# A change to a kernel

A Trainium2 kernel in raw Bass. Each change is traced through the code before it is run; then its result is given, and at the end why.

## The inputs

From the reference program:

~~~python
kernel_name = 'mk_adj_resnorm_d2_adj_r2_12f4eb'
_drawn_inputs = setup_inputs
def setup_inputs(seed: int=0):
    np.random.seed(seed)
    _w = jnp.asarray
    def _rec_inputs():
        import jax
        import jax.numpy as jnp
        _gk = jax.random.key(seed)
        x = -0.0002928 + 1 * jax.random.normal(jax.random.fold_in(_gk, 1), (16, 512, 256), jnp.float32)
        _w = (1.0 + jnp.arange(512, dtype=jnp.float32)) ** (-0.5)
        _w = _w / _w.mean()
        _pij = jnp.clip(0.0078125 * _w[:, None] * _w[None, :], 0.0, 1.0)
        _a = jax.random.uniform(jax.random.fold_in(_gk, 2), (16, 512, 512)) < _pij
        _a = jnp.logical_or(_a, jnp.eye(512, dtype=bool))
        _af = _a.astype(jnp.float32)
        _af = _af * jax.random.uniform(jax.random.fold_in(_gk, 3), (16, 512, 512), jnp.float32, 0.05, 1)
        adj = _af
        return (x, adj)
    x, adj = _rec_inputs()
    def _L0_gnn_setup():
        import jax, jax.numpy as jnp
        import numpy as np
        N = 4096
        F = 256
        C = 256
        key = jax.random.key(seed)
        k1, k2, k3 = jax.random.split(key, 3)
        X = jax.random.normal(k1, (1, N, F), dtype=jnp.float32)
        A = jax.random.uniform(k2, (1, N, N), dtype=jnp.float32)
        kernel = jax.random.normal(k3, (F, C), dtype=jnp.float32) * (1.0 / np.sqrt(F))
        bias = jnp.zeros((C,), dtype=jnp.float32)
        return {'X': X, 'A': A, 'kernel': kernel, 'bias': bias}
    _L0_gnn_all = _L0_gnn_setup()
    _L0_gnn_in = {k: v for k, v in _L0_gnn_all.items() if k in ('kernel', 'bias')}
    del _L0_gnn_all
    def _L1_gnn_setup():
        import jax, jax.numpy as jnp
        import numpy as np
        B, N, DIN, DOUT, K = (4, 1024, 256, 256, 3)
        key = jax.random.key(seed)
        ks = jax.random.split(key, 8)
        X = jax.random.normal(ks[0], (B, N, DIN), dtype=jnp.float32)
        A = jax.random.uniform(ks[1], (B, N, N), dtype=jnp.float32)
        Wv = jax.random.normal(ks[2], (DIN, DOUT), dtype=jnp.float32) * 0.02
        bv = jax.random.normal(ks[3], (DOUT,), dtype=jnp.float32) * 0.02
        aw = jax.random.normal(ks[4], (2 * DOUT, 1), dtype=jnp.float32) * 0.05
        ab = jax.random.normal(ks[5], (1,), dtype=jnp.float32) * 0.05
        Wk = jax.random.normal(ks[6], (K, DIN, DOUT), dtype=jnp.float32) * 0.02
        bk = jax.random.normal(ks[7], (K, DOUT), dtype=jnp.float32) * 0.02
        return {'X': X, 'A': A, 'Wv': Wv, 'bv': bv, 'aw': aw, 'ab': ab, 'Wk': Wk, 'bk': bk}
    _L1_gnn_all = _L1_gnn_setup()
    _L1_gnn_in = {k: v for k, v in _L1_gnn_all.items() if k in ('Wv', 'bv', 'aw', 'ab', 'Wk', 'bk')}
    del _L1_gnn_all
    return {'x': x, 'adj': adj, 'L0_gnn_kernel': _L0_gnn_in['kernel'], 'L0_gnn_bias': _L0_gnn_in['bias'], 'L1_gnn_Wv': _L1_gnn_in['Wv'], 'L1_gnn_bv': _L1_gnn_in['bv'], 'L1_gnn_aw': _L1_gnn_in['aw'], 'L1_gnn_ab': _L1_gnn_in['ab'], 'L1_gnn_Wk': _L1_gnn_in['Wk'], 'L1_gnn_bk': _L1_gnn_in['bk']}
def setup_inputs(seed=0):
    import zlib
    import numpy as np
    out = dict(_drawn_inputs(seed))
    spreads = {'L0_gnn_bias': (0.0, 0.1)}
    factors = {'L1_gnn_Wv': 2.96, 'L1_gnn_bv': 8.0, 'L1_gnn_aw': 3.019}
    for name, (base, spread) in spreads.items():
        noise = np.random.default_rng([zlib.crc32(name.encode()), seed]).standard_normal(out[name].shape)
        drawn = base * np.exp(spread * noise) if base else spread * noise
        out[name] = jnp.asarray(drawn.astype(out[name].dtype))
    for name, factor in factors.items():
        out[name] = (out[name] * factor).astype(out[name].dtype)
    return out
~~~

## The kernel

This version passes the check below. Parts that the changes do not touch are left out, as marked.

~~~python
from contextlib import ExitStack
import concourse.bass as bass
from concourse import mybir
F32 = mybir.dt.float32
F32R = mybir.dt.float32r
ALU = mybir.AluOpType
ACT = mybir.ActivationFunctionType
AX_X = mybir.AxisListType.X
P = 128
SLOPE = 0.2
NORM_EPS = 1e-5
SUM_EPS = 1e-12
def graph_layers(nc, x, adj, adj_t, kern, bias, wv, bv, aw, ab, wk, bk, out):
    G, N, F = x.shape
    NB = N // P
# ... lines 16 to 23 left out
    out_rows = out.rearrange("g (b p) f -> (g b) p f", p=P)
    def graph_of(rows, t):
        return rows[bass.ds(t, NB), :, :].rearrange("b p f -> p b f")
    with ExitStack() as ctx:
        def sb(name, shape, dt=F32):
            return ctx.enter_context(nc.sbuf_tensor(name, shape, dt))
        def sem(name):
            return ctx.enter_context(nc.semaphore(name))
        agg_ps = [ctx.enter_context(nc.psum_tensor(f"agg_ps{f}", [P, N], F32)) for f in range(FB)]
        ring = [ctx.enter_context(nc.psum_tensor(f"ring{i}", [P, 512], F32)) for i in range(NB)]
        turn_ps = [ctx.enter_context(nc.psum_tensor(f"turn_ps{f}", [P, N], F32)) for f in range(FB)]
        target_ps = turn_ps[0]
        def spare_ps(i):
            return agg_ps[i // 2][:, (i % 2) * F:(i % 2 + 1) * F]
        w2s_hi, w2s_lo = sb("w2s_hi", [P, FB, NE], F32R), sb("w2s_lo", [P, FB, NE], F32R)
        w1_hi, w1_lo = sb("w1_hi", [P, FB, F], F32R), sb("w1_lo", [P, FB, F], F32R)
        w0_hi, w0_lo = sb("w0_hi", [P, FB, F], F32R), sb("w0_lo", [P, FB, F], F32R)
        kern_hi, kern_lo = sb("kern_hi", [P, FB, F], F32R), sb("kern_lo", [P, FB, F], F32R)
        bias0 = sb("bias0", [P, F])
        bias1 = sb("bias1", [P, F])
# ... lines 44 to 46 left out
        minus_half = sb("minus_half", [P, NB])
        a_t = [sb(f"a_t{k}", [P, NB, N]) for k in range(2)]
        a_nat = sb("a_nat", [P, NB, N])
        xin = [sb(f"xin{k}", [P, NB, F]) for k in range(2)]
        ah_hi, ah_lo = sb("ah_hi", [P, NB, N], F32R), sb("ah_lo", [P, NB, N], F32R)
        diag = sb("diag", [P, NB, P])
        deg = sb("deg", [P, NB])
        deg1 = sb("deg1", [P, NB])
        dh = [sb(f"dh{k}", [P, NB]) for k in range(2)]
        xd_hi, xd_lo = sb("xd_hi", [P, NB, F], F32R), sb("xd_lo", [P, NB, F], F32R)
        y_hi, y_lo = sb("y_hi", [P, FB, N], F32R), sb("y_lo", [P, FB, N], F32R)
        h0 = sb("h0", [P, NB, F])
        r0 = sb("r0", [P, NB, F])
        x1 = [sb(f"x1_{k}", [P, NB, F]) for k in range(2)]
        x1t_hi, x1t_lo = sb("x1t_hi", [P, FB, N], F32R), sb("x1t_lo", [P, FB, N], F32R)
# ... lines 62 to 64 left out
        u0 = sb("u0", [P, NB, F])
        u1 = sb("u1", [P, NB, F])
        v2_hi, v2_lo = sb("v2_hi", [P, NB, NE], F32R), sb("v2_lo", [P, NB, F], F32R)
        exp_a = sb("exp_a", [P, NB, N])
        exp_b = sb("exp_b", [P, NB, N])
        s_hi, s_lo = sb("s_hi", [P, NB, N], F32R), sb("s_lo", [P, NB, N], F32R)
        row_sum = sb("row_sum", [P, NB])
        row_inv = sb("row_inv", [P, NB])
# ... lines 73 to 79 stand in the diff
        var_eps = [sb(f"var_eps{k}", [P, NB]) for k in range(2)]
        rstd = [sb(f"rstd{k}", [P, NB]) for k in range(2)]
        shift = [sb(f"shift{k}", [P, NB]) for k in range(2)]
        pace = sb("pace", [P, 1])
# ... lines 84 to 89 left out
        bv_rep = exp_b[:, 3, 0:F]
        dots = exp_b[:, 3, F:2 * F]
        bk_rep = h1[:, 0:3, :]
# ... lines 93 to 99 left out
        ld_nat = sem("ld_nat")
        out_free = sem("out_free")
# ... lines 102 to 113 left out
        sv1_done = sem("sv1_done")
# ... lines 115 to 119 left out
        u1_done = sem("u1_done")
        u0_done = sem("u0_done")
        x1_done = sem("x1_done")
        exp_done = sem("exp_done")
# ... lines 124 to 129 stand in the diff
        r0_done = sem("r0_done")
        stat0_done = sem("stat0_done")
        agr0_done = sem("agr0_done")
        eps0_done = sem("eps0_done")
        shift0_done = sem("shift0_done")
# ... lines 135 to 140 left out
        sum_done = sem("sum_done")
        inv_done = sem("inv_done")
        v1_done = sem("v1_done")
        v1_lo_done = sem("v1_lo_done")
        h1_done = sem("h1_done")
        r1_done = sem("r1_done")
        stat1_done = sem("stat1_done")
        agr1_done = sem("agr1_done")
        eps1_done = sem("eps1_done")
        shift1_done = sem("shift1_done")
        deg_done = sem("deg_done")
        deg1_done = sem("deg1_done")
        dh_done = sem("dh_done")
        diag_done = sem("diag_done")
        s_done = sem("s_done")
        low_done = sem("low_done")
        ah_lo_done = sem("ah_lo_done")
        u0_bias_done = sem("u0_bias_done")
        rstd0_done = sem("rstd0_done")
        rstd1_done = sem("rstd1_done")
# ... lines 161 to 164 left out
        def diagonal(tensor, width):
            full = tensor[:, 0, 0:P]
            return bass.AP(full.tensor, full.offset, [list(full.ap[0]), [width + P, NB], [1, P]])
# ... lines 168 to 170 left out
        def _(sp):
            def load_x(t, k):
                sp.dma_start(xin[k][:, :, :], graph_of(x_rows, t)).then_inc(ld_x[k], 16)
            def load_nat(t):
                sp.dma_start(a_nat[:, :, :], graph_of(adj_rows, t)).then_inc(ld_nat, 16)
            def load_at_block(t, k, j):
                sp.dma_start(a_t[k][:, j, :], adj_t_rows[bass.ds(t + j, 1), :, :].rearrange("b p f -> p (b f)"))\
# ... lines 178 to 181 left out
            def store(t):
                sp.wait_ge(out_done, t + 4)
                sp.dma_start(graph_of(out_rows, t), y_out[:, :, :]).then_inc(out_free, 16)
            def ahead(t, k):
                sp.wait_ge(x1_done, t + 4)
                load_x(t + 8, k)
                sp.wait_ge(deg_done, t + 8)
                load_nat(t + 8)
                for j in range(NB):
                    sp.wait_ge(s_done, t + j + 1)
                    load_at_block(t + 8, k, j)
            def load_weights(dst, w, landed):
                sp.dma_start(dst, w.rearrange("(f p) n -> p f n", p=P)).then_inc(landed, 16)
# ... lines 195 to 199 left out
            load_weights(w2s_raw[:, :, 0:F], wk[2], ld_w)
            load_weights(w1_raw, wk[1], ld_w)
            load_weights(w0_raw, wk[0], ld_w)
            sp.wait_ge(deg_done, 4)
# ... lines 204 to 206 left out
            ahead(0, 0)
            with sp.Fori(4, 4 * (G - 4) - 3, 8) as t0:
                for half in range(2):
                    t = t0 + 4 * half
# ... lines 211 to 219 stand in the diff
                for n, (l_hi, l_lo, r_hi, r_lo) in enumerate(terms):
                    pe.matmul(dst[:, 0:r_hi.shape[-1]], l_hi, r_hi, start=(start and n == 0), stop=False)
                    pe.matmul(dst[:, 0:r_lo.shape[-1]], l_hi, r_lo, start=False, stop=False)
                    last = pe.matmul(dst[:, 0:r_hi.shape[-1]], l_lo, r_hi, start=False,
                                     stop=(stop and n == len(terms) - 1))
                return last
            def aggregate(t, between=None, early=False):
                pe.wait_ge(ah_lo_done, t + 4)
                pe.wait_ge(xd_lo_done, t + 4)
                for f in range(FB):
                    if not early:
                        pe.wait_ge(u0_done, t - 8 + FS * (f + 1))
                    cols = slice(f * P, (f + 1) * P)
                    terms = [(xd_hi[:, j, cols], xd_lo[:, j, cols], ah_hi[:, j, :], ah_lo[:, j, :])
                             for j in range(NB)]
                    if f == 0:
                        three_passes(agg_ps[f], terms[:1], stop=False)
                        if between:
                            between()
                        last = three_passes(agg_ps[f], terms[1:], start=False)
                    else:
                        last = three_passes(agg_ps[f], terms)
                    last.then_inc(agg_done, FS)
            def times_kernel(t, first=False):
                pe.wait_ge(y_lo_done, t + 4)
                for i in range(NB):
                    if not first:
                        pe.wait_ge(u1_done, t - 4 + i + 1)
                    rows = slice(i * P, (i + 1) * P)
                    three_passes(ring[i], [(y_hi[:, f, rows], y_lo[:, f, rows], kern_hi[:, f, :], kern_lo[:, f, :])
                                           for f in range(FB)]).then_inc(kern_done, 1)
            def turn_x1(t, k, first=False):
                pe.wait_ge(x1_done, t + 4)
                for f in range(FB):
                    if not first:
                        pe.wait_ge(exp_done if f == 0 else x1t_lo_done, t)
                    for i in range(NB):
                        last = pe.transpose(turn_ps[f][:, i * P:(i + 1) * P], x1[k][:, i, f * P:(f + 1) * P],
                                            ident[:, :])
                    last.then_inc(turn_done, FS)
            def x1_rows(f, i):
                rows = slice(i * P, (i + 1) * P)
                return x1t_hi[:, f, rows], x1t_lo[:, f, rows]
            def times_w2(t, first=False):
                pe.wait_ge(x1t_lo_done, t + 4)
                for i in range(NB):
                    pe.wait_ge(h0_done if first else h1_done, (t + 4 if first else t) - 4 + i + 1)
                    three_passes(ring[i], [(*x1_rows(f, i), w2s_hi[:, f, :], w2s_lo[:, f, :]) for f in range(FB)])\
                        .then_inc(u2_done, 1)
            def times_w1(t):
                for i in range(NB):
                    pe.wait_ge(v2_lo_done, t + i + 1)
                    three_passes(ring[i], [(*x1_rows(f, i), w1_hi[:, f, :], w1_lo[:, f, :]) for f in range(FB)])\
                        .then_inc(uw1_done, 1)
            def times_w0(t, last=False):
                pe.wait_ge(y_lo_done, t + 4 if last else t + 8)
                for i in range(NB):
                    three_passes(spare_ps(i), [(*x1_rows(f, i), w0_hi[:, f, :], w0_lo[:, f, :]) for f in range(FB)])\
                        .then_inc(uw0_done, 1)
            def spread_targets(t):
                pe.wait_ge(score_done, t + 4)
                for i in range(NB):
                    last = pe.transpose(target_ps[:, i * P:(i + 1) * P],
                                        score[:, i, 1:2].to_broadcast([P, P]), ident[:, :])
                last.then_inc(target_done, 4)
            def times_s_v2(t):
                for i in range(NB):
                    pe.wait_ge(h0_done, t + 4 + i + 1)
                    rows = slice(i * P, (i + 1) * P)
                    for j in range(NB):
                        if i == 0:
                            pe.wait_ge(s_lo_done, t + j + 1)
                        done = three_passes(ring[i], [(s_hi[:, j, rows], s_lo[:, j, rows], v2_hi[:, j, :],
                                                       v2_lo[:, j, :])], start=(j == 0), stop=(j == NB - 1))
                    done.then_inc(sv2_done, 1)
            def times_s_v2_by_source(t):
                for j in range(NB):
                    pe.wait_ge(s_lo_done, t + j + 1)
                    for i in range(NB):
                        if j == 0:
                            pe.wait_ge(u1_done, t + i + 1)
                        rows = slice(i * P, (i + 1) * P)
                        done = three_passes(ring[i], [(s_hi[:, j, rows], s_lo[:, j, rows], v2_hi[:, j, :], v2_lo[:, j, :])],
# ... lines 303 to 320 stand in the diff
                if last:
                    times_w0(t, last)
                    times_s_v2_by_source(t)
# ... lines 324 to 339 stand in the diff
                for half in range(2):
                    graph(t0 + 4 * half, 1 - half)
            graph(4 * (G - 1), 1, last=True)
        @block.scalar
        def _(act):
            def high_adj(t, k, first=False):
                act.wait_ge(ld_at[k], loaded_at(k, t))
# ... lines 347 to 355 stand in the diff
                act.wait_ge(ld_x[k], loaded(k, t))
                act.wait_ge(dh_done, t + 4)
                if not first:
                    act.wait_ge(agg_done, t)
                for i in range(NB):
                    act.activation(xd_hi[:, i, :], xin[k][:, i, :], ACT.Copy, scale=dh[k][:, i:i + 1])\
# ... lines 362 to 369 left out
            def high_v2(t):
                for i in range(NB):
                    act.wait_ge(score_done, t + i + 1)
                    act.activation(v2_hi[:, i, 0:F], ring[i][:, 0:F], ACT.Copy).then_inc(v2_hi_done, 1)
            def take_u1(t, i):
                act.wait_ge(uw1_done, t + i + 1)
                act.activation(u1[:, i, :], ring[i][:, 0:F], ACT.Copy).then_inc(u1_done, 1)
# ... lines 377 to 379 left out
            def norm_x1(t, k, i):
                if i == 0:
                    act.wait_ge(shift0_done, t + 4)
                act.activation(x1[k][:, i, :], r0[:, i, :], ACT.Identity, scale=rstd[0][:, i:i + 1],
                               bias=shift[0][:, i:i + 1]).then_inc(x1_done, 1)
            def exps(t, j):
# ... lines 386 to 389 left out
                act.activation(exp_b[:, j, :], target_ps[:, :], ACT.Exp, bias=sj_slope[:, j:j + 1], scale=SLOPE)\
                   .then_inc(exp_done, 1)
            def high_s(t, j):
                act.wait_ge(s_done, t + j + 1)
                act.activation(s_hi[:, j, :], exp_b[:, j, :], ACT.Copy).then_inc(s_hi_done, 1)
# ... lines 395 to 406 stand in the diff
                for j in range(NB - 1):
                    exps(t, j)
                if not last:
                    high_y(t + 4, 0)
# ... lines 411 to 419 stand in the diff
                high_s(t, 3)
                take_u1(t, 3)
                if ahead:
                    row_sums(t + 8)
# ... lines 424 to 426 left out
                if not last:
                    norm_x1(t + 4, 1 - k, 0)
                high_v1(t, 2, 1)
                if not last:
                    norm_x1(t + 4, 1 - k, 1)
                high_v1(t, 3, 1)
                take_u0(t, 0)
                if not last:
                    norm_x1(t + 4, 1 - k, 2)
                take_u0(t, 1)
                if not last:
                    norm_x1(t + 4, 1 - k, 3)
# ... lines 439 to 450 stand in the diff
            high_xd(0, 0, first=True)
            high_y(0, 0)
            row_sums(4)
# ... lines 454 to 461 stand in the diff
                for half in range(2):
                    graph(t0 + 4 * half, 1 - half)
# ... lines 464 to 471 stand in the diff
                for i in range(first_block, first_block + 2):
                    dve.wait_ge(xd_hi_done, t + i + 1)
                    dve.scalar_tensor_tensor(xd_lo[:, i, :], xin[k][:, i, :], dh[k][:, i:i + 1],
                                             xd_hi[:, i, :].bitcast(F32), ALU.mult, ALU.subtract)\
                       .then_inc(xd_lo_done, 1)
            def low_y(t, f):
                dve.wait_ge(y_hi_done, t + FS * (f + 1))
                dve.tensor_tensor(y_lo[:, f, :], agg_ps[f][:, :], y_hi[:, f, :].bitcast(F32), ALU.subtract)\
                   .then_inc(y_lo_done, FS)
            def layer0_out(t, k, i):
                dve.wait_ge(kern_done, t + i + 1)
                dve.scalar_tensor_tensor(h0[:, i, :], ring[i][:, 0:F], dh[k][:, i:i + 1], bias0[:, :],
                                         ALU.mult, ALU.add).then_inc(h0_done, 1)
            def residual0(t, k, i):
                dve.wait_ge(h0_done, t + i + 1)
                dve.scalar_tensor_tensor(r0[:, i, :], h0[:, i, :], 0.0, xin[k][:, i, :],
                                         ALU.max, ALU.add).then_inc(r0_done, 1)
# ... lines 489 to 503 stand in the diff
                    dve.tensor_tensor(x1t_lo[:, f, :], turn_ps[f][:, :], x1t_hi[:, f, :].bitcast(F32), ALU.subtract)\
                       .then_inc(x1t_lo_done, FS)
            def take_v2(t):
                for s in range(NB + 1):
                    if s == NB:
                        source_scores(t)
                    if s < NB:
                        dve.wait_ge(u2_done, t + s + 1)
                        dve.tensor_copy(score[:, s, :], ring[s][:, S_J:S_I + 1]).then_inc(score_done, 1)
                    if s >= 1:
                        i = s - 1
                        dve.wait_ge(v2_hi_done, t + i + 1)
                        dve.tensor_tensor(v2_lo[:, i, :], ring[i][:, 0:F], v2_hi[:, i, 0:F].bitcast(F32),
                                          ALU.subtract).then_inc(v2_lo_done, 1)
            def source_scores(t):
                dve.wait_ge(score_done, t + 4)
                dve.tensor_scalar(sj[:, :], score[:, :, 0], score_bias[:, 0:1], None, ALU.add).then_inc(sj_done, 2)
                dve.tensor_scalar(sj_slope[:, :], score[:, :, 0], score_bias[:, 0:1], SLOPE, ALU.add, ALU.mult)\
# ... lines 522 to 525 left out
            def low_s(t, j):
                dve.wait_ge(s_hi_done, t + j + 1)
                dve.tensor_tensor(s_lo[:, j, :], exp_b[:, j, :], s_hi[:, j, :].bitcast(F32), ALU.subtract)\
                   .then_inc(s_lo_done, 1)
            def sum_rows(t, i):
# ... lines 531 to 539 stand in the diff
                                         ALU.mult, ALU.add).then_inc(v1_done, 1)
            def low_v1(t, i, n):
                dve.wait_ge(v1_hi_done, t + i + n)
                dve.tensor_tensor(v1_lo[:, i:i + n, :], v1[:, i:i + n, :], v1_hi[:, i:i + n, :].bitcast(F32),
                                  ALU.subtract).then_inc(v1_lo_done, n)
            def make_h1(t, i):
                dve.wait_ge(sv1_done, t + i + 1)
# ... lines 547 to 579 stand in the diff
                larger_exp(t, 3)
# ... lines 581 to 590 stand in the diff
                    layer0_out(t + 4, 1 - k, 0)
                low_s(t, 3)
                if not last:
# ... lines 594 to 601 left out
                    sum_rows(t, 0)
                    residual0(t + 4, 1 - k, 3)
                    invert_rows(t, 0)
                    layer0_stats(t + 4, 2)
                    make_v1(t, 0)
                    layer0_stats(t + 4, 3)
                    sum_rows(t, 1)
                    moments(t + 4, 0, stat0_done, agr0_done)
# ... lines 610 to 654 stand in the diff
            dve.tensor_copy(ah_hi[:, :, :], a_t[0][:, :, :]).then_inc(ah_hi_done, 4)
# ... lines 656 to 663 stand in the diff
            dve.wait_ge(diag_done, 4)
            dve.tensor_tensor(diagonal(ah_lo, N), diag[:, :, :], diagonal(ah_hi, N).bitcast(F32), ALU.subtract)\
               .then_inc(ah_lo_done, 4)
# ... lines 667 to 671 left out
            dve.tensor_tensor(kern_lo[:, :, :], kern_raw, kern_hi[:, :, :].bitcast(F32), ALU.subtract)\
# ... lines 673 to 675 left out
            done = 1
            for c in range(2):
                for f in range(FB):
                    dve.tensor_tensor_reduce(dots, wv_raw[:, f, :], aw_rep[:, c, :], 1.0, 0.0, ALU.mult, ALU.add,
                                             w2s_raw[:, f, F + c:F + c + 1]).then_inc(set_dve, 1)
                    done += 1
                    dve.wait_ge(set_dve, done)
                dve.tensor_tensor_reduce(dots, bv_rep, aw_rep[:, c, :], 1.0, 0.0, ALU.mult, ALU.add,
                                         bv_dot[:, c:c + 1]).then_inc(set_dve, 1)
                done += 1
                dve.wait_ge(set_dve, done)
            dve.scalar_tensor_tensor(score_bias[:, :], bv_dot[:, 0:1], ab_rep[:, :], bv_dot[:, 1:2],
                                     ALU.add, ALU.add)
            low_y(0, 0)
            dve.tensor_tensor(bias1[:, :], bk_rep[:, 0, :], bk_rep[:, 1, :], ALU.add)
# ... lines 691 to 693 left out
            done += 1
            low_y(0, 1)
            for s in range(NB + 2):
                if s < NB:
                    layer0_out(0, 0, s)
                if 1 <= s <= NB:
                    residual0(0, 0, s - 1)
                if s >= 2:
# ... lines 702 to 710 stand in the diff
                split = dve.tensor_tensor(lo[:, :, :], raw, hi[:, :, :].bitcast(F32), ALU.subtract)
            split.then_inc(weights_ready, 1)
            low_x1t(0)
            dve.wait_ge(weights_ready, 1)
            graph(0, 0, first=True)
            with dve.Fori(4, 4 * (G - 4) - 3, 8) as t0:
                for half in range(2):
                    graph(t0 + 4 * half, 1 - half)
# ... lines 719 to 727 stand in the diff
                if j == 0:
                    pool.wait_ge(ld_at[k], loaded_at(k, t))
                pool.wait_ge(max_done, t + j + 1)
                pool.tensor_tensor(exp_b[:, j, :], a_t[k][:, j, :], exp_a[:, j, :], ALU.mult).then_inc(s_done, 1)
            def degrees(t, k):
                pool.wait_ge(deg_done, t + 4)
                pool.tensor_tensor(deg1[:, :], deg[:, :], ones4[:, :], ALU.add).then_inc(deg1_done, 4)
                pool.wait_ge(deg1_done, t + 4)
                pool.tensor_tensor(dh[k][:, :], deg1[:, :], minus_half[:, :], ALU.pow).then_inc(dh_done, 4)
            def add_identity(t, k):
                pool.wait_ge(ld_at[k], loaded_at(k, t))
                pool.wait_ge(ah_lo_done, t)
                pool.tensor_tensor(diag[:, :, :], diagonal(a_t[k], N), on_diagonal, ALU.add).then_inc(diag_done, 2)
            def high_diagonal(t, k):
                pool.wait_ge(ah_hi_done, t + 4)
                pool.tensor_tensor(diagonal(ah_hi, N), diagonal(a_t[k], N), on_diagonal, ALU.add)\
                    .then_inc(diag_done, 2)
            def low_adj(t, k, j):
                if j == 0:
# ... lines 747 to 763 stand in the diff
                if not first:
                    root(t - 4, 1, eps1_done, rstd1_done)
                if ahead:
                    degrees(t + 8, k)
# ... lines 768 to 779 stand in the diff
            pool.wait_ge(const_ready, 3)
            pool.affine_select(out=ident[:, :], in_=ident[:, :], compare_op=ALU.not_equal, fill=1.0, base=0,
                               pattern=[[-1, P]], channel_multiplier=1).then_inc(const_ready, 1)
            pool.wait_ge(const_ready, 4)
            pool.memset(y_out[:, 0, 0:1], 0.0).then_inc(out_free, 16)
# ... lines 785 to 787 left out
            high_diagonal(4, 1)
            low_adj(4, 1, 0)
            low_adj(4, 1, 1)
# ... lines 791 to 796 stand in the diff
                for half in range(2):
                    graph(t0 + 4 * half, 1 - half)
# ... lines 799 to 805 stand in the diff
    import numpy as _np
    import concourse.bacc as _bacc
    from concourse import mybir as _mybir
# ... lines 809 to 823 left out
~~~

## The check

Each version is built for the chip and then run in the instruction-level simulator with its race detector on. The run must end, and the outputs must be finite and agree with the reference within bounds. A version can fail by a data race, a semaphore race, a deadlock, NaN or inf, wrong values, a read of memory that it has not written, or a refusal by the build. The simulator fills memory that was never written with NaN and refuses most reads of bytes that still belong to an earlier tile.

## Change 1, to the kernel above

~~~diff
--- before.py
+++ after.py
@@ -73,7 +73,7 @@
         v1 = sb("v1", [P, NB, F])
         v1_hi, v1_lo = sb("v1_hi", [P, NB, F], F32R), sb("v1_lo", [P, NB, F], F32R)
         h1 = sb("h1", [P, NB, F])
-        r1 = sb("r1", [P, NB, F])
+        r1 = [sb(f"r1_{k}", [P, NB, F]) for k in range(2)]
         y_out = sb("y_out", [P, NB, F])
         stats = [sb(f"stats{k}", [P, NB, 6]) for k in range(2)]
         mean_var = [sb(f"mean_var{k}", [P, NB, 2]) for k in range(2)]
@@ -124,6 +124,7 @@
         s_hi_done = sem("s_hi_done")
         v1_hi_done = sem("v1_hi_done")
         out_done = sem("out_done")
+        last_out_done = sem("last_out_done")
         xd_lo_done = sem("xd_lo_done")
         y_lo_done = sem("y_lo_done")
         h0_done = sem("h0_done")
@@ -211,9 +212,14 @@
                     ahead(t, 1 - half)
                     store(t - 4)
             ahead(4 * (G - 3), 1)
-            for g in range(G - 4, G):
+            for g in range(G - 4, G - 1):
                 store(4 * g)
-            sp.wait_ge(out_free, 16 * (G + 1))
+            for half in range(2):
+                blocks = slice(2 * half, 2 * half + 2)
+                sp.wait_ge(out_done, 4 * (G - 1) + half + 1)
+                sp.wait_ge(last_out_done, half + 1)
+                sp.dma_start(graph_of(out_rows, 4 * (G - 1))[:, blocks, :], y_out[:, blocks, :]).then_inc(out_free, 16)
+            sp.wait_ge(out_free, 16 * (G + 2))
         @block.tensor
         def _(pe):
             def three_passes(dst, terms, start=True, stop=True):
@@ -303,18 +309,19 @@
                                             start=(j == 0), stop=(j == NB - 1))
                         if j == NB - 1:
                             done.then_inc(sv2_done, 1)
-            def times_s_v1(t, i, last=False):
-                if i == 0:
-                    pe.wait_ge(v1_lo_done, t + 4)
+            def times_s_v1(t, i, sources=range(NB)):
+                pe.wait_ge(v1_lo_done, t + 4 if NB - 1 in sources else t + 1)
                 rows = slice(i * P, (i + 1) * P)
-                three_passes(ring[i], [(s_hi[:, j, rows], s_lo[:, j, rows], v1_hi[:, j, :], v1_lo[:, j, :])
-                                       for j in range(NB)]).then_inc(sv1_done, 1)
+                done = three_passes(ring[i], [(s_hi[:, j, rows], s_lo[:, j, rows], v1_hi[:, j, :], v1_lo[:, j, :])
+                                              for j in sources], start=0 in sources, stop=NB - 1 in sources)
+                if NB - 1 in sources:
+                    done.then_inc(sv1_done, 1)
             def graph(t, k, first=False, last=False):
                 times_w2(t, first)
-                if first or last:
+                if last:
                     spread_targets(t)
                 else:
-                    aggregate(t + 4, between=lambda: spread_targets(t))
+                    aggregate(t + 4, between=lambda: spread_targets(t), early=first)
                 times_w1(t)
                 if not last:
                     times_kernel(t + 4)
@@ -324,16 +331,18 @@
                 else:
                     times_s_v2(t)
                     times_w0(t)
-                for i in range(NB):
-                    times_s_v1(t, i, last)
+                if last:
+                    for i in range(NB):
+                        times_s_v1(t, i, sources=[0])
+                for i in range(NB):
+                    times_s_v1(t, i, range(1 if last else 0, NB))
                     if i == 1 and not last:
                         turn_x1(t + 4, 1 - k)
             pe.wait_ge(const_ready, 4)
             aggregate(0, early=True)
             pe.wait_ge(kernel_ready, 1)
             times_kernel(0, first=True)
-            pe.wait_ge(y_lo_done, 4)
-            aggregate(4, between=lambda: turn_x1(0, 0, first=True), early=True)
+            turn_x1(0, 0, first=True)
             pe.wait_ge(weights_ready, 1)
             graph(0, 0, first=True)
             with pe.Fori(4, 4 * (G - 2) - 3, 8) as t0:
@@ -347,9 +356,9 @@
                 if not first:
                     act.wait_ge(agg_done, t)
                 act.activation(ah_hi[:, :, :], a_t[k][:, :, :], ACT.Copy).then_inc(ah_hi_done, 4)
-            def row_sums(t):
+            def row_sums(t, blocks=NB):
                 act.wait_ge(ld_nat, t * 4 + 16)
-                for i in range(NB):
+                for i in range(blocks):
                     act.activation(a_nat[:, i, :], a_nat[:, i, :], ACT.Copy, accum_out=deg[:, i:i + 1])\
                        .then_inc(deg_done, 1)
             def high_xd(t, k, first=False):
@@ -395,12 +404,12 @@
             def high_v1(t, i, n):
                 act.wait_ge(v1_done, t + i + n)
                 act.activation(v1_hi[:, i:i + n, :], v1[:, i:i + n, :], ACT.Copy).then_inc(v1_hi_done, n)
-            def norm_out(t, first_block):
+            def norm_out(t, k, first_block, n=2):
+                act.wait_ge(shift1_done, t + (first_block + 2 if n == 1 else 4))
                 if first_block == 0:
-                    act.wait_ge(shift1_done, t + 4)
                     act.wait_ge(out_free, t * 4 + 16)
-                for i in range(first_block, first_block + 2):
-                    act.activation(y_out[:, i, :], r1[:, i, :], ACT.Identity, scale=rstd[1][:, i:i + 1],
+                for i in range(first_block, first_block + n):
+                    act.activation(y_out[:, i, :], r1[k][:, i, :], ACT.Identity, scale=rstd[1][:, i:i + 1],
                                    bias=shift[1][:, i:i + 1]).then_inc(out_done, 1)
             def graph(t, k, first=False, last=False, ahead=True):
                 high_v2(t)
@@ -411,9 +420,9 @@
                 exps(t, NB - 1)
                 if not last:
                     high_y(t + 4, 1)
+                take_u1(t, 0)
                 high_s(t, 0)
                 high_s(t, 1)
-                take_u1(t, 0)
                 take_u1(t, 1)
                 high_s(t, 2)
                 take_u1(t, 2)
@@ -439,12 +448,12 @@
                 take_u0(t, 2)
                 take_u0(t, 3)
                 if not first:
-                    norm_out(t - 4, 0)
+                    norm_out(t - 4, 1 - k, 0)
                 if not last:
                     high_x1t(t + 4)
                 if not first:
-                    norm_out(t - 4, 2)
-            row_sums(0)
+                    norm_out(t - 4, 1 - k, 2)
+            row_sums(0, blocks=2)
             for dst, src in ((aw_rep[:, 0, :], aw[0:F, 0]), (aw_rep[:, 1, :], aw[F:2 * F, 0]), (bv_rep, bv),
                              (bk_rep, bk), (bias0[:, :], bias), (ab_rep[:, :], ab)):
                 act.dma_start(dst, src.partition_broadcast(P)).then_inc(ld_rep, 16)
@@ -454,8 +463,8 @@
             high_y(0, 1)
             high_adj(4, 1)
             high_xd(4, 1)
-            for i in range(NB):
-                norm_x1(0, 0, i)
+            norm_x1(0, 0, 0)
+            norm_x1(0, 0, 1)
             high_x1t(0)
             graph(0, 0, first=True)
             with act.Fori(4, 4 * (G - 4) - 3, 8) as t0:
@@ -464,8 +473,8 @@
             graph(4 * (G - 3), 1)
             graph(4 * (G - 2), 0, ahead=False)
             graph(4 * (G - 1), 1, last=True, ahead=False)
-            norm_out(4 * (G - 1), 0)
-            norm_out(4 * (G - 1), 2)
+            norm_out(4 * (G - 1), 1, 0, n=1)
+            norm_out(4 * (G - 1), 1, 2, n=1)
         @block.vector
         def _(dve):
             def low_xd(t, k, first_block):
@@ -489,15 +498,15 @@
             def layer0_stats(t, i):
                 dve.wait_ge(r0_done, t + i + 1)
                 dve.bn_stats(stats[0][:, i, :], r0[:, i, :]).then_inc(stat0_done, 1)
-            def moments(t, layer, stat_done, agr_done):
-                dve.wait_ge(stat_done, t + 4)
+            def moments(t, layer, stat_done, agr_done, i0=0, n=NB):
+                dve.wait_ge(stat_done, t + i0 + n)
                 dve.memset(pace[:, :], 0.0)
-                for i in range(NB):
+                for i in range(i0, i0 + n):
                     dve.bn_aggr(mean_var[layer][:, i, :], stats[layer][:, i, :]).then_inc(agr_done, 1)
-            def add_eps(t, layer, agr_done, eps_done):
-                dve.wait_ge(agr_done, t + 4)
-                dve.tensor_scalar(var_eps[layer][:, :], mean_var[layer][:, :, 1], NORM_EPS, None, ALU.add)\
-                   .then_inc(eps_done, 4)
+            def add_eps(t, layer, agr_done, eps_done, i0=0, n=NB):
+                dve.wait_ge(agr_done, t + i0 + n)
+                dve.tensor_scalar(var_eps[layer][:, i0:i0 + n], mean_var[layer][:, i0:i0 + n, 1], NORM_EPS, None,
+                                  ALU.add).then_inc(eps_done, n)
             def low_x1t(t):
                 for f in range(FB):
                     dve.wait_ge(x1t_hi_done, t + FS * (f + 1))
@@ -531,9 +540,9 @@
                 dve.wait_ge(sv2_done, t + i + 1)
                 dve.tensor_scalar(row_sum[:, i:i + 1], ring[i][:, F:F + 1], SUM_EPS, None, ALU.add)\
                    .then_inc(sum_done, 1)
-            def invert_rows(t, i):
-                dve.wait_ge(sum_done, t + i + 1)
-                dve.reciprocal(row_inv[:, i:i + 1], row_sum[:, i:i + 1]).then_inc(inv_done, 1)
+            def invert_rows(t, i, n=1):
+                dve.wait_ge(sum_done, t + i + n)
+                dve.reciprocal(row_inv[:, i:i + n], row_sum[:, i:i + n]).then_inc(inv_done, n)
             def make_v1(t, i):
                 dve.wait_ge(inv_done, t + i + 1)
                 dve.scalar_tensor_tensor(v1[:, i, :], ring[i][:, 0:F], row_inv[:, i:i + 1], u1[:, i, :],
@@ -547,33 +556,36 @@
                 dve.wait_ge(u0_bias_done, t + i + 1)
                 dve.scalar_tensor_tensor(h1[:, i, :], ring[i][:, 0:F], row_inv[:, i:i + 1], u0[:, i, :],
                                          ALU.mult, ALU.add).then_inc(h1_done, 1)
-            def layer1_out(t, k):
-                dve.wait_ge(h1_done, t + 4)
-                dve.scalar_tensor_tensor(r1[:, :, :], h1[:, :, :], 0.0, x1[k][:, :, :], ALU.max, ALU.add)\
-                   .then_inc(r1_done, 4)
-            def layer1_out_block(t, k, i):
-                dve.wait_ge(h1_done, t + i + 1)
-                dve.scalar_tensor_tensor(r1[:, i, :], h1[:, i, :], 0.0, x1[k][:, i, :], ALU.max, ALU.add)\
-                   .then_inc(r1_done, 1)
-            def layer1_stats(t, i, n=2):
-                if i == 0 or n == 1:
-                    dve.wait_ge(r1_done, t + 4 if n == 2 else t + i + 1)
-                for m in range(i, i + n):
-                    dve.bn_stats(stats[1][:, m, :], r1[:, m, :]).then_inc(stat1_done, 1)
-            def shift_by(t, layer, rstd_done, shift_done):
-                dve.wait_ge(rstd_done, t + 4)
-                dve.scalar_tensor_tensor(shift[layer][:, :], mean_var[layer][:, :, 0], -1.0, rstd[layer][:, :],
-                                         ALU.mult, ALU.mult).then_inc(shift_done, 4)
+            def layer1_out(t, k, i, n=1):
+                dve.wait_ge(h1_done, t + i + n)
+                dve.scalar_tensor_tensor(r1[k][:, i:i + n, :], h1[:, i:i + n, :], 0.0, x1[k][:, i:i + n, :],
+                                         ALU.max, ALU.add).then_inc(r1_done, n)
+            def layer1_stats(t, k, i):
+                dve.wait_ge(r1_done, t + i + 1)
+                dve.bn_stats(stats[1][:, i, :], r1[k][:, i, :]).then_inc(stat1_done, 1)
+            def shift_by(t, layer, rstd_done, shift_done, i0=0, n=NB):
+                dve.wait_ge(rstd_done, t + i0 + n)
+                dve.scalar_tensor_tensor(shift[layer][:, i0:i0 + n], mean_var[layer][:, i0:i0 + n, 0], -1.0,
+                                         rstd[layer][:, i0:i0 + n], ALU.mult, ALU.mult).then_inc(shift_done, n)
+            def norm_block(dst, src, layer, i):
+                return dve.tensor_scalar(dst[:, i, :], src[:, i, :], rstd[layer][:, i:i + 1],
+                                         shift[layer][:, i:i + 1], ALU.mult, ALU.add)
+            def low_adj(t, k, j):
+                dve.wait_ge(diag_done, t + 4)
+                dve.tensor_tensor(ah_lo[:, j, :], a_t[k][:, j, :], ah_hi[:, j, :].bitcast(F32), ALU.subtract)\
+                   .then_inc(low_done, 1)
             def graph(t, k, first=False, last=False, ahead=True):
                 take_v2(t)
                 if not first:
-                    layer1_out(t - 4, 1 - k)
+                    layer1_out(t - 4, 1 - k, 2, n=2)
+                    layer1_stats(t - 4, 1 - k, 1)
                 larger_exp(t, 0)
                 if not first:
-                    layer1_stats(t - 4, 0)
+                    layer1_stats(t - 4, 1 - k, 2)
+                    layer1_stats(t - 4, 1 - k, 3)
                 larger_exp(t, 1)
                 if not first:
-                    layer1_stats(t - 4, 2)
+                    moments(t - 4, 1, stat1_done, agr1_done)
                 larger_exp(t, 2)
                 if not last:
                     low_y(t + 4, 0)
@@ -581,10 +593,8 @@
                 if not last:
                     low_y(t + 4, 1)
                 if not first:
-                    moments(t - 4, 1, stat1_done, agr1_done)
+                    add_eps(t - 4, 1, agr1_done, eps1_done)
                 low_s(t, 0)
-                if not first:
-                    add_eps(t - 4, 1, agr1_done, eps1_done)
                 low_s(t, 1)
                 low_s(t, 2)
                 if not last:
@@ -610,45 +620,53 @@
                     invert_rows(t, 1)
                     add_eps(t + 4, 0, agr0_done, eps0_done)
                     make_v1(t, 1)
+                    sum_rows(t, 2)
+                    invert_rows(t, 2)
+                    make_v1(t, 2)
+                    shift_by(t + 4, 0, rstd0_done, shift0_done)
+                    sum_rows(t, 3)
+                    invert_rows(t, 3)
+                    make_v1(t, 3)
+                    low_v1(t, 2, 1)
+                    low_v1(t, 3, 1)
                 else:
-                    for i in range(2):
+                    for i in range(NB):
                         sum_rows(t, i)
-                        invert_rows(t, i)
-                        make_v1(t, i)
-                sum_rows(t, 2)
-                invert_rows(t, 2)
-                make_v1(t, 2)
-                if not last:
-                    shift_by(t + 4, 0, rstd0_done, shift0_done)
-                low_v1(t, 0, 2)
-                sum_rows(t, 3)
-                invert_rows(t, 3)
-                make_v1(t, 3)
-                low_v1(t, 2, 1)
-                low_v1(t, 3, 1)
+                    invert_rows(t, 0, n=NB)
+                    make_v1(t, 0)
+                    make_v1(t, 1)
+                    low_v1(t, 0, 1)
+                    make_v1(t, 2)
+                    make_v1(t, 3)
+                    low_v1(t, 1, 1)
+                    low_v1(t, 2, 2)
                 if not first:
                     shift_by(t - 4, 1, rstd1_done, shift1_done)
                 if ahead:
                     low_xd(t + 8, k, 0)
                     low_xd(t + 8, k, 2)
-                make_h1(t, 0)
-                make_h1(t, 1)
                 if last:
-                    dve.wait_ge(out_done, t)
-                    layer1_out_block(t, k, 0)
-                    layer1_stats(t, 0, 1)
-                    layer1_out_block(t, k, 1)
+                    for s in range(NB + 2):
+                        if s >= 2:
+                            layer1_stats(t, k, s - 2)
+                        if s < NB:
+                            make_h1(t, s)
+                        if 1 <= s <= NB:
+                            layer1_out(t, k, s - 1)
+                        if s in (3, 5):
+                            moments(t, 1, stat1_done, agr1_done, s - 3, 2)
+                            add_eps(t, 1, agr1_done, eps1_done, s - 3, 2)
                 else:
+                    make_h1(t, 0)
+                    if ahead:
+                        low_adj(t + 8, k, NB - 1)
+                    make_h1(t, 1)
+                    layer1_out(t, k, 0)
+                    layer1_stats(t, k, 0)
                     low_x1t(t + 4)
-                make_h1(t, 2)
-                if last:
-                    layer1_stats(t, 1, 1)
-                    layer1_out_block(t, k, 2)
-                    layer1_stats(t, 2, 1)
-                make_h1(t, 3)
-                if last:
-                    layer1_out_block(t, k, 3)
-                    layer1_stats(t, 3, 1)
+                    make_h1(t, 2)
+                    layer1_out(t, k, 1)
+                    make_h1(t, 3)
             dve.memset(v2_hi[:, :, F:F + 1].bitcast(F32), 1.0)
             dve.memset(v2_hi[:, :, F + 1:F + 2].bitcast(F32), 0.0)
             dve.wait_ge(ld_at[0], loaded_at(0, 0))
@@ -656,8 +674,12 @@
             dve.wait_ge(const_ready, 4)
             dve.tensor_tensor(diag[:, :, :], diagonal(a_t[0], N), on_diagonal, ALU.add).then_inc(diag_done, 2)
             dve.wait_ge(ah_hi_done, 4)
-            dve.tensor_tensor(ah_lo[:, :, :], a_t[0][:, :, :], ah_hi[:, :, :].bitcast(F32), ALU.subtract)\
-               .then_inc(low_done, 4)
+            for half in (slice(0, 2), slice(2, 4)):
+                dve.tensor_tensor(ah_lo[:, half, :], a_t[0][:, half, :], ah_hi[:, half, :].bitcast(F32),
+                                  ALU.subtract).then_inc(low_done, 2)
+                if half.start == 0:
+                    dve.wait_ge(ld_nat, 16)
+                    dve.tensor_reduce(deg[:, 2:4], a_nat[:, 2:4, :], AX_X, ALU.add).then_inc(deg_done, 2)
             dve.wait_ge(diag_done, 2)
             dve.wait_ge(low_done, 4)
             dve.tensor_copy(diagonal(ah_hi, N), diag[:, :, :]).then_inc(diag_done, 2)
@@ -702,9 +724,12 @@
                     layer0_stats(0, s - 2)
             moments(0, 0, stat0_done, agr0_done)
             add_eps(0, 0, agr0_done, eps0_done)
+            shift_by(0, 0, rstd0_done, shift0_done)
+            dve.wait_ge(shift0_done, 4)
+            norm_block(x1[0], r0, 0, 2).then_inc(x1_done, 1)
+            norm_block(x1[0], r0, 0, 3).then_inc(x1_done, 1)
             low_xd(4, 1, 0)
             low_xd(4, 1, 2)
-            shift_by(0, 0, rstd0_done, shift0_done)
             dve.wait_ge(set_dve, done)
             dve.tensor_tensor(bias1[:, :], bias1[:, :], bk_rep[:, 2, :], ALU.add)
             for lo, raw, hi in ((w2s_lo, w2s_raw, w2s_hi), (w1_lo, w1_raw, w1_hi), (w0_lo, w0_raw, w0_hi)):
@@ -719,9 +744,11 @@
             graph(4 * (G - 3), 1)
             graph(4 * (G - 2), 0, ahead=False)
             graph(4 * (G - 1), 1, last=True, ahead=False)
-            moments(4 * (G - 1), 1, stat1_done, agr1_done)
-            add_eps(4 * (G - 1), 1, agr1_done, eps1_done)
-            shift_by(4 * (G - 1), 1, rstd1_done, shift1_done)
+            for i in (0, 2):
+                shift_by(4 * (G - 1), 1, rstd1_done, shift1_done, i, 2)
+                dve.wait_ge(out_free, 4 * 4 * (G - 1) + 16)
+                dve.wait_ge(shift1_done, 4 * (G - 1) + i + 2)
+                norm_block(y_out, r1[1], 1, i + 1).then_inc(last_out_done, 1)
         @block.gpsimd
         def _(pool):
             def make_s(t, k, j):
@@ -747,17 +774,21 @@
                     pool.wait_ge(diag_done, t + 4)
                 pool.tensor_tensor(ah_lo[:, j, :], a_t[k][:, j, :], ah_hi[:, j, :].bitcast(F32), ALU.subtract)\
                     .then_inc(low_done, 1)
-                if j == NB - 1:
-                    pool.wait_ge(low_done, t + 4)
-                    pool.tensor_tensor(diagonal(ah_lo, N), diag[:, :, :], diagonal(ah_hi, N).bitcast(F32),
-                                       ALU.subtract).then_inc(ah_lo_done, 4)
+            def low_diagonal(t):
+                pool.wait_ge(low_done, t + 4)
+                pool.tensor_tensor(diagonal(ah_lo, N), diag[:, :, :], diagonal(ah_hi, N).bitcast(F32),
+                                   ALU.subtract).then_inc(ah_lo_done, 4)
             def add_bias(t, i):
                 pool.wait_ge(u0_done, t + i + 1)
                 pool.tensor_tensor(u0[:, i, :], u0[:, i, :], bias1[:, :], ALU.add).then_inc(u0_bias_done, 1)
-            def root(t, layer, eps_done, rstd_done):
-                pool.wait_ge(eps_done, t + 4)
-                pool.tensor_tensor(rstd[layer][:, :], var_eps[layer][:, :], minus_half[:, :], ALU.pow)\
-                    .then_inc(rstd_done, 4)
+            def root(t, layer, eps_done, rstd_done, i=0, n=NB):
+                pool.wait_ge(eps_done, t + i + n)
+                pool.tensor_tensor(rstd[layer][:, i:i + n], var_eps[layer][:, i:i + n], minus_half[:, 0:n], ALU.pow)\
+                    .then_inc(rstd_done, n)
+            def low_v1(t, i, n):
+                pool.wait_ge(v1_hi_done, t + i + n)
+                pool.tensor_tensor(v1_lo[:, i:i + n, :], v1[:, i:i + n, :], v1_hi[:, i:i + n, :].bitcast(F32),
+                                   ALU.subtract).then_inc(v1_lo_done, n)
             def graph(t, k, first=False, last=False, ahead=True):
                 for j in range(NB):
                     make_s(t, k, j)
@@ -768,12 +799,15 @@
                     add_identity(t + 8, k)
                 if not last:
                     root(t + 4, 0, eps0_done, rstd0_done)
+                    low_v1(t, 0, 2)
                 if ahead:
                     high_diagonal(t + 8, k)
                 for i in range(NB):
                     add_bias(t, i)
-                    if ahead:
+                    if ahead and i < NB - 1:
                         low_adj(t + 8, k, i)
+                if ahead:
+                    low_diagonal(t + 8)
             pool.memset(ident[:, :], 0.0).then_inc(const_ready, 1)
             pool.memset(ones4[:, :], 1.0).then_inc(const_ready, 1)
             pool.memset(minus_half[:, :], -0.5).then_inc(const_ready, 1)
@@ -791,6 +825,7 @@
             root(0, 0, eps0_done, rstd0_done)
             low_adj(4, 1, 2)
             low_adj(4, 1, 3)
+            low_diagonal(4)
             pool.wait_ge(weights_ready, 1)
             graph(0, 0, first=True)
             with pool.Fori(4, 4 * (G - 4) - 3, 8) as t0:
@@ -799,7 +834,8 @@
             graph(4 * (G - 3), 1)
             graph(4 * (G - 2), 0, ahead=False)
             graph(4 * (G - 1), 1, last=True, ahead=False)
-            root(4 * (G - 1), 1, eps1_done, rstd1_done)
+            root(4 * (G - 1), 1, eps1_done, rstd1_done, 0, 2)
+            root(4 * (G - 1), 1, eps1_done, rstd1_done, 2, 2)
 _NAMES = ['x', 'adj', 'L0_gnn_kernel', 'L0_gnn_bias', 'L1_gnn_Wv', 'L1_gnn_bv', 'L1_gnn_aw', 'L1_gnn_ab',
           'L1_gnn_Wk', 'L1_gnn_bk']
 def kernel(**inputs):
~~~

### Trace

1. Hunks in order.
 - `r1` becomes `r1[0..1]`. `last_out_done` is new.
 - SP: the last graph is stored in halves, and the final wait is `16 * (G + 2)`.
 - PE: `times_s_v1` gains `sources`. The last graph runs source 0 into all four `ring` banks first. Graph 0 now contains `aggregate(4)`.
 - ACT: `row_sums(0, blocks=2)`; `norm_out` takes `k, n`; `take_u1(t, 0)` moves earlier; `norm_x1(0)` covers blocks 0 and 1 only.
 - DVE: `moments`, `add_eps`, `shift_by`, `invert_rows` take ranges. `layer1_out` is split across two graphs. `low_adj(t + 8, k, 3)` moves here. The last graph's v1 and h1 sections are reordered, and `dve.wait_ge(out_done, t)` is removed. Setup computes `deg[:, 2:4]` and normalises x1 blocks 2 and 3. The tail normalises output blocks 1 and 3.
 - Pool: `low_diagonal` is separate, `low_v1(t, 0, 2)` is new, `root` takes ranges.

2. `deg_done` in setup. ACT adds 1 + 1 and DVE adds 2, total 4. Can a wait for 4 be met by other increments? `row_sums(4)` needs `ld_nat` 32, and SP issues that load only after `sp.wait_ge(deg_done, 4)`. ACT rewrites `a_nat` blocks 0 and 1 while DVE reads 2:4 after `ld_nat` 16, so the bytes are disjoint.

3. `low_done` now has two writers. For graph t+8 Pool adds 3 and DVE adds 1. DVE waits `diag_done` t+12, which needs `high_diagonal(t + 8)` on Pool. That comes after `low_diagonal(t + 4)`, which waited for `low_done` t+8. The earlier total is therefore complete, and the next wait, t+12, needs all four.
 The write to `ah_lo[:, 3, :]` must follow `aggregate(t + 4)`. `high_diagonal` waits for `ah_hi_done` t+12, and ACT's `high_adj` waits for `agg_done` t+8, so it does. The read of `a_t[k]` block 3 precedes its reload, because `s_done` needs `max_done` from a later DVE instruction, and DVE is a strict FIFO by the Trainium skill's TensorE page ("Matmul & The Clock Gate").

4. Can DVE's `low_adj` deadlock? Pool must first pass `low_v1(t, 0, 2)`, which needs `v1_hi_done` t+2 from ACT, from v1 blocks 0 and 1. DVE makes those before its `low_adj`. Pool's `root(t - 4, 1)` needs `eps1_done`, issued early in the DVE graph. No cycle appears in the printed lines; the ACT lines around `high_v1(t, 0, ...)` are left out.

5. Pool's `low_v1` reads `v1[:, 0:2]`. The next overwrite is `make_v1(t + 4, 0)`, behind `sv2_done` t+5, which PE raises after `times_s_v1(t)` passed `v1_lo_done` t+4. Those four are Pool's 2 plus DVE's 1 + 1. In ordinary graphs nobody waits for a partial count. This closes.

6. `r1[k]` for graph t reuses the buffer of graph t-8. `norm_out(t - 8)` ends ACT's graph t-4, and DVE in graph t has waited for `v2_hi_done` t+1 and later, issued by ACT after it. `stats[1][0]` for t is written after `moments(t - 4, 1)`, whose reads DVE has waited for through `agr1_done` in `add_eps(t - 4, 1)`.

7. Setup x1: ACT adds 2 and DVE adds 2 to `x1_done`. `turn_x1(0)` and SP wait for 4. Increments for graph 4 need `shift0_done` 8, issued later by DVE. DVE waits for `shift0_done` 4 before `norm_block`. The removed PE `y_lo_done` 4 wait is still carried by `times_kernel(0)` through `pe.wait_ge(y_lo_done, t + 4)` before `aggregate(4)` writes `agg_ps`.

8. Last graph, t = 4(G-1), `ring` banks. DVE's printed order is
 `make_v1(t, 0)`, `make_v1(t, 1)`, `low_v1(t, 0, 1)`, `make_v1(t, 2)`, `make_v1(t, 3)`, `low_v1(t, 1, 1)`, `low_v1(t, 2, 2)`.
 Each `make_v1(t, i)` reads `ring[i][:, 0:F]`. After `low_v1(t, 0, 1)`, `v1_lo_done` is t+1.
 PE runs `times_s_v1(t, i, sources=[0])` for i = 0..3, waiting for `t + 4 if NB - 1 in sources else t + 1`. With sources [0] that is t+1. `start=0 in sources` is True, so each first matmul overwrites `ring[i]`.
 Is `ring[2]` free? `v1_lo_done` at t+1 proves that `make_v1` 0 and 1 are complete. It proves nothing for `make_v1(t, 2)` and `make_v1(t, 3)`, queued after that increment. PE passes i = 0 and 1, then writes `ring[2]` and `ring[3]` with no further wait than the same t+1.
 Before the change the wait was t+4, whose increments all followed the four `make_v1` calls. No other wait sits in the function. Nothing orders DVE's reads of `ring[2]` and `ring[3]` before these PE writes. The Trainium skill's PSUM page ("Partial Sum Buffer") says a TensorE write and a VectorE read in one bank and quadrant at once is a collision, with wrong reads. The work on rings 0 and 1 gives DVE some time, but that is timing, not an ordering.

9. Does interleaving the accumulation groups harm values? Each of the four groups has its own bank, so a start flag in one leaves the others' bits alone. The second phase uses `start=False` for sources 1..3 and waits for t+4. Values are right apart from step 8.

10. Last graph, `rstd[1]` and `shift[1]`. ACT's graph ends with `take_u0(t, 3)`, then `norm_out(t - 4, 1 - k, 0)` and `(..., 2)`, reading all four columns of both.
 Pool's tail `root(t, 1, ..., 0, 2)` writes `rstd[1][:, 0:2]` after `eps1_done` t+2. DVE raises that at s = 3, after `make_h1(t, 3)`, which waits for `u0_bias_done` t+4, and so back to ACT's `take_u0(t, 3)`. That lies before `norm_out(t - 4)` in ACT's queue. The `sv1_done` path through PE reaches no later ACT work either.
 The removed `dve.wait_ge(out_done, t)` was what held the new statistics behind those reads. Doubling `r1` covers r1 only; `rstd[1]` and `shift[1]` remain single. DVE's `shift_by` waits only for `rstd1_done` t+2, and its `out_free` wait comes after it. This is a second unordered pair.

11. Output tail. `out_free` starts at 16 and gains 16(G-1) from the whole stores, giving 16G, which equals DVE's `4 * 4 * (G - 1) + 16`. The two half stores give 16(G + 2). Half 0 needs `out_done` +1 and `last_out_done` 1 (blocks 0 and 1); half 1 needs +2 and 2. Counts close and no hang results.

12. Ranking. Step 8 comes first in program order, in the last graph: PE writes to `ring[2]` and `ring[3]` against DVE reads. Step 10 follows. Both are missing orderings on every schedule, even where timing happens to keep the accesses apart. The forecast is a data race reported by the detector; the remaining doubt is only whether it flags accesses that do not overlap in time.

Verdict before the run: it fails with a data race (chance of passing: 8 in 100).

### Result

The version failed with a data race.

~~~text
PsumBankConflict: PSUM bank conflict (core 0): PE WRITE(ring2) and the earlier DVE READ(ring2) both use PSUM bank 4, partitions 0-31, and nothing orders them: the earlier instruction is DVE instruction #1256 and engine PE is only synchronized with DVE instructions through #1255.
Prior Instruction I-2815 : DVE TensorScalarPtr wait:S[inv_done]>=63 out=[dt.float32@v1_set+512:[[1024, 128], [1, 256]]] in=[dt.float32@ring2_set:[[512, 128], [1, 256]], dt.float32@row_inv_set+2:[[4, 128], [1, 1]], dt.float32@u1_set+512:[[1024, 128], [1, 256]]] op0=AluOpType.mult reverse0=False op1=AluOpType.add reverse1=False apply_transpose=False is_tensor_scalar_addr=False is_scalar_tensor_tensor=True is_tensor_tensor_scan=False negate_second_output=False  update:S[v1_done]++1
Current Instruction I-1263 :  PE Matmult wait:S[v1_lo_done]>=61 out=[dt.float32@ring2_set:[[512, 128], [1, 256]]] in=[dt.float32r@v1_hi_set:[[1024, 128], [1, 256]], dt.float32r@s_hi_set+256:[[2048, 128], [1, 128]]] start_tensor_calc=True stop_tensor_calc=False tile_size=(128, 128) tile_position=(0, 0) 
~~~

## Trying a fix

Step 8 found it: with G = 16, t = 60, the PE wait `v1_lo_done>=61` is t+1, and the DVE read waiting `inv_done>=63` is `make_v1(t, 2)`. The repair needs `v1_done` per ring, and an `out_done` wait before Pool's tail for step 10.

~~~diff
--- before.py
+++ after.py
@@ -334,4 +334,5 @@
                 if last:
                     for i in range(NB):
+                        pe.wait_ge(v1_done, t + i + 1)
                         times_s_v1(t, i, sources=[0])
                 for i in range(NB):
@@ -835,4 +836,5 @@
             graph(4 * (G - 2), 0, ahead=False)
             graph(4 * (G - 1), 1, last=True, ahead=False)
+            pool.wait_ge(out_done, 4 * (G - 1))
             root(4 * (G - 1), 1, eps1_done, rstd1_done, 0, 2)
             root(4 * (G - 1), 1, eps1_done, rstd1_done, 2, 2)
~~~

Each source-0 write now follows its ring's `make_v1`, whose increments do not depend on this PE phase. Pool's wait puts `rstd[1]` behind ACT's last reads of graph G-2, and `shift[1]` follows through `rstd1_done`. Those ACT reads need no tail work, so no cycle appears. No count changes. The remaining risk is another fault in the last graph or tail that the early stop hid. Chance of passing: 88 in 100.

The patched version passed the check.

The run confirms that the two waits together let the version pass the check; it was not run on a chip, and neither wait was tested alone. On the printed lines both cure real missing orders. PE gives up starting source 0 in rings 2 and 3 before their `make_v1`. The try's "per ring" is wider than the repair needs: for rings 0 and 1 the new `v1_done` wait adds no order, since `v1_lo_done` at `t + 1` already implies their two reads. The Pool wait is slightly wide: the first `root` writes columns 0 and 1, for which `out_done` at `4 * (G - 1) - 2` would do.

## Why change 1 failed

The deciding rule is in the message and in the Trainium skill's PSUM page: PE and DVE accesses to one bank and quadrant must be ordered. Before the change, the `t + 4` wait covered all four reads, and `dve.wait_ge(out_done, t)` kept the last graph's `rstd[1]` and `shift[1]` behind ACT's reads.

A chip would be exposed too. By that PSUM page an overlap raises `PSUM_COLLISION` and corrupts reads. A PE write that lands first also destroys the `s_v2` sum that `make_v1` needs. How often either happens was not run.

The trace in hindsight. The forecast was right, and step 8 decided it, naming the pair in the message. One side remark in step 8 is false: "whose increments all followed the four `make_v1` calls". In the old order `low_v1(t, 0, 2)` came before `make_v1(t, 3)`, so only the last two of the four increments followed all four; the full count of `t + 4` still covered them. Step 4 rested partly on left-out ACT lines, as it said. The runs do not settle step 10: the second fault holds on the printed lines but was never reported or run alone. The patched version does not have it, since `pool.wait_ge(out_done, 4 * (G - 1))` restores the order, and `shift_by` follows through `rstd1_done`.

To carry over. When a change lets PE start on a partial count of a semaphore, check for each PSUM bank it overwrites that this count, or another wait, puts the last DVE or ACT access to the quadrants written before PE's write, not merely that the operands are ready. When a wait is removed because one buffer was doubled, list the other single buffers it also protected.
